# A change to a kernel

A Trainium2 kernel in Tile for eight cores. Each change is traced through the code before it is run; then its result is given, and at the end why.

## The inputs

From the reference program:

~~~python
kernel_name = 'mk_recurrent_d1_jaxref_r4_dbd21a'
_drawn_inputs = setup_float32
def setup_float32(seed: int=0):
    np.random.seed(seed)
    _w = jnp.asarray
    def _L0_attn_setup():
        import jax, jax.numpy as jnp
        import numpy as np
        K_FACTOR = 0.5
        key = jax.random.key(0)
        k1, k2, k3, k4 = jax.random.split(key, 4)
        B, S, H, I = (1, 512, 1024, 2752)
        x = jax.random.normal(k1, (B, S, H), dtype=jnp.float32)
        w_gate = jax.random.normal(k2, (I, H), dtype=jnp.float32) * 0.02
        w_up = jax.random.normal(k3, (I, H), dtype=jnp.float32) * 0.02
        w_down = jax.random.normal(k4, (H, I), dtype=jnp.float32) * 0.02
        return {'x': x, 'w_gate': w_gate, 'w_up': w_up, 'w_down': w_down}
    _L0_attn_in = _L0_attn_setup()
    def _L0_ffn_setup():
        import jax, jax.numpy as jnp
        import numpy as np
        D = 1024
        F = 2752
        B, S = (4, 512)
        key = jax.random.key(0)
        k_x, k_g, k_u, k_d = jax.random.split(key, 4)
        scale = 0.02
        return {'x': jax.random.normal(k_x, (B, S, D), dtype=jnp.float32), 'W_gate': jax.random.normal(k_g, (F, D), dtype=jnp.float32) * scale, 'W_up': jax.random.normal(k_u, (F, D), dtype=jnp.float32) * scale, 'W_down': jax.random.normal(k_d, (D, F), dtype=jnp.float32) * scale}
    _L0_ffn_in = _L0_ffn_setup()
    _d = {'L0_attn_x': _L0_attn_in['x'], 'L0_attn_w_gate': _L0_attn_in['w_gate'], 'L0_attn_w_up': _L0_attn_in['w_up'], 'L0_attn_w_down': _L0_attn_in['w_down'], 'L0_ffn_W_gate': _L0_ffn_in['W_gate'], 'L0_ffn_W_up': _L0_ffn_in['W_up'], 'L0_ffn_W_down': _L0_ffn_in['W_down']}
    _x0 = _d['L0_attn_x']
    _d['L0_attn_x'] = jax.random.normal(jax.random.fold_in(jax.random.key(0), 1), (4, 512, 1024), dtype=_x0.dtype)
    del _x0
    return _d
def setup_float32(seed=0):
    import zlib
    import numpy as np
    out = dict(_drawn_inputs(seed))
    spreads = {}
    factors = {}
    for name, (base, spread) in spreads.items():
        noise = np.random.default_rng([zlib.crc32(name.encode()), seed]).standard_normal(out[name].shape)
        drawn = base * np.exp(spread * noise) if base else spread * noise
        out[name] = jnp.asarray(drawn.astype(out[name].dtype))
    for name, factor in factors.items():
        out[name] = (out[name] * factor).astype(out[name].dtype)
    return out
def setup_inputs():
    return {k: jnp.asarray(v).astype(jnp.bfloat16) for k, v in setup_float32(0).items()}
~~~

## The kernel

This version passes the check below.

~~~python
import concourse.bass as bass
from concourse import mybir
from concourse.libnrt import PhysicalAddress, get_dma_mask_from_physical, logical_to_physical_core_id
from concourse.masks import make_identity
F32 = mybir.dt.float32
BF = mybir.dt.bfloat16
F16 = mybir.dt.float16
U16 = mybir.dt.uint16
A = mybir.AluOpType
AF = mybir.ActivationFunctionType
E = mybir.EngineType
ALL = ("core_a", "core_b", "hbm")
D = 1024
I = 2752
W = I // 8
KEEP = I - I // 2
NB = 22
NP = NB * 128
Q = I // 4
WIN = W - 32
REST = 88
PIECES = {
    0: ((0, 32), (32, 32), (64, 32), (96, 32), (128, 64), (192, 64), (256, 88)),
    1: ((0, 64), (64, 64), (128, 128), (256, 88)),
}
CHUNKS = ((0, 8), (8, 8), (16, 6))
STORES = ((0, 0, 512), (0, 512, 512), (1, 0, 256), (1, 256, 256), (1, 512, 256), (1, 768, 256))
ROUNDS = ((0, 0, 512), (0, 512, 512), (1, 0, 256), (1, 256, 256), (1, 512, 256), (1, 768, 128), (1, 896, 128))
RG = [list(range(8))]
MATS = ["L0_attn_w_gate", "L0_attn_w_up", "L0_ffn_W_gate", "L0_ffn_W_up", "L0_ffn_W_down", "L0_attn_w_down"]
def input_shard_spec():
    spec = {name: (ALL, None) for name in MATS if "W_gate" not in name and "W_up" not in name}
    spec["L0_attn_x"] = (("core_a", "core_b"), "hbm", None)
    return spec
def kernel(tc, ins, outs):
    nc = tc.nc
    x = ins["L0_attn_x"]
    out = outs[0]
    SYNC = mybir.DependencyInfo(mybir.DependencyClass.Sync, mybir.DependencyReason.DATA)
    with (
        tc.sbuf_pool(name="sb", bufs=1) as sb,
        tc.psum_pool(name="ps", bufs=1) as ps,
    ):
        ident = sb.tile([128, 128], BF, name="ident")
        make_identity(nc, ident[:])
        eps = sb.tile([128, 1], F32, name="eps")
        nc.vector.memset(eps[:], 1e-5)
        xs = sb.tile([128, 2, D], BF, name="xs")
        xnT = sb.tile([128, 2, 8, 128], BF, name="xnT")
        hT = sb.tile([128, 16, 256], BF, name="hT")
        hTr = sb.tile([128, 2, 128, 6], BF, name="hTr")
        hTa = sb.tile([128, 2, 128, NB], BF, name="hTa")
        sk = sb.tile([128, 4 * NP], BF, name="sk", tag="sk", bufs=1)
        s = [sk[:, t * NP:(t + 1) * NP] for t in range(2)]
        key = [sk[:, (2 + t) * NP:(3 + t) * NP].bitcast(F16) for t in range(2)]
        kb = [key[t].bitcast(U16) for t in range(2)]
        turned = [sk[:, (2 + t) * NP:(3 + t) * NP] for t in range(2)]
        send_a = sb.tile([128, 4 * I], BF, name="send_a", tag="sendA", bufs=1)
        hr = sb.tile([128, 2, 6 * 128], BF, name="hr")
        send_d = [sb.tile([128, NB * 128], BF, name=f"send_d{i}") for i in range(2)]
        nat = {}
        slots = {}
        last_tr = {}
        def by_rank(ap):
            return ap.rearrange("p (r f) -> p r f", r=8)
        def load_rows(m, a0, a1, engines=(nc.sync,), after=None):
            if m not in nat:
                nat[m] = sb.tile([128, 11 * 256], BF, name=f"nat{m}", tag="nat", bufs=2)
            w = ins[MATS[m]]
            if m < 2 and a1 - a0 == 1:
                r0 = 32 * a0 if a0 < 10 else WIN
                nc.sync.dma_start(out=nat[m][:, 256 * a0:256 * a1],
                                  in_=w[r0:r0 + 32, :].rearrange("i (b d) -> b i d", b=4))
                return
            for b in range(4):
                eng = engines[b * len(engines) // 4]
                part = nat[m][32 * b:32 * b + 32, :]
                cols = slice(256 * b, 256 * b + 256)
                if m == 5:
                    d_ = [eng.dma_start(out=part[:, 0:4 * Q].rearrange("i (a r k) -> i a r k", a=4, r=2)[:, :, r, :],
                                        in_=w[:, W * (4 * r + b):W * (4 * r + b + 1)].rearrange("(a i) k -> i a k", i=32))
                          for r in range(2)]
                elif m == 4:
                    o = part[:, 0:4 * Q].rearrange("i (a k) -> i a k", a=4)
                    d_ = [eng.dma_start(out=o[:, :, d0:d0 + dn], in_=w[:, s0:s0 + dn].rearrange("(a i) k -> i a k", i=32))
                          for d0, s0, dn in ((0, 512 * b, 512), (512, 2048 + 2 * REST * b, 2 * REST))]
                elif m >= 2:
                    wv = w[0:2048, :].rearrange("(u k) d -> k u d", u=8)
                    d_ = [eng.dma_start(out=part[:, 0:2 * D].rearrange("i (u d) -> i u d", u=8), in_=wv[bass.ds(offs[0], 32), :, cols])]
                    o = part[:, 2 * D:2 * D + 768].rearrange("i (a d) -> i a d", a=3)
                    rows = w[bass.ds(offs[1], REST), cols]
                    rows = bass.AP(rows.tensor, rows.offset, [[D, 32], [28 * D, 3], [1, 256]], runtime_checks=rows.runtime_checks)
                    d_.append(eng.dma_start(out=o, in_=rows))
                else:
                    v = part.rearrange("i (a d) -> i a d", a=11)
                    n = min(a1, 10)
                    d_ = []
                    if a0 < n:
                        d_.append(eng.dma_start(out=v[:, a0:n, :], in_=w[32 * a0:32 * n, cols].rearrange("(a i) d -> i a d", i=32)))
                    if a1 == 11:
                        d_.append(eng.dma_start(out=v[:, 10, :], in_=w[WIN:W, cols]))
                if after is not None:
                    for q in d_:
                        tc.add_manual_dep(q.ins, after.ins.name, SYNC, reason="load order")
        def send_ap(m, i):
            if m >= 4:
                k0, n = CHUNKS[i]
                return send_d[m - 4][:, k0 * 128:(k0 + n) * 128]
            if m >= 2:
                o = m * I + i * D
                return send_a[:, o:o + (D if i < 2 else 8 * REST)]
            off, w = PIECES[m][i]
            return send_a[:, m * I + off * 8:m * I + (off + w) * 8]
        def turn(m, i):
            if m == 5:
                k0, n = CHUNKS[i]
                iv = nat[m][:, 0:4 * Q].rearrange("p (a r k) -> p r a k", a=4, r=2)
                ov = send_d[1][:].rearrange("p (c r a d) -> p r a c d", r=2, a=4, d=32)
                c0, c1 = k0 // 2, min((k0 + n) // 2, 10)
                for r in range(2):
                    last_tr[m, i] = nc.vector.transpose(
                        ov[:, r, :, c0:c1, :], iv[:, r, :, 32 * c0:32 * c1].rearrange("p a (c i) -> p a c i", i=32))
                    if i == 2:
                        last_tr[m, i] = nc.vector.transpose(ov[:, r, :, 10, :], iv[:, r, :, WIN:W])
                return
            if m == 4:
                k0, n = CHUNKS[i]
                iv = nat[m][:, 0:4 * Q].rearrange("p (a k) -> p a k", a=4)
                ov = send_d[0][:].rearrange("p (c a d) -> p a c d", a=4, d=32)
                if i < 2:
                    last_tr[m, i] = nc.vector.transpose(
                        ov[:, :, k0:k0 + n, :], iv[:, :, 32 * k0:32 * (k0 + n)].rearrange("p a (c i) -> p a c i", i=32))
                    return
                for r in range(2):
                    o = 512 + REST * r
                    nc.vector.transpose(ov[:, :, 16 + r:20:2, :], iv[:, :, o:o + 64].rearrange("p a (c i) -> p a c i", i=32))
                    last_tr[m, i] = nc.vector.transpose(ov[:, :, 20 + r, :], iv[:, :, o + REST - 32:o + REST])
                return
            if m >= 2 and i == 2:
                sv = send_ap(m, i).rearrange("p (c f) -> p c f", c=8)
                nv = nat[m][:, 2 * D:2 * D + 768].rearrange("p (a c d) -> p a c d", a=3, c=8)
                for a in range(3):
                    last_tr[m, i] = nc.vector.transpose(sv[:, :, 28 * a:28 * a + 32], nv[:, a])
                return
            if m >= 2:
                sv = send_ap(m, i).rearrange("p (c b i) -> p b c i", c=8, b=4)
                nv = nat[m][:, 0:2 * D].rearrange("p (b j c d) -> p j b c d", b=4, j=2, c=8)[:, i]
                last_tr[m, i] = nc.vector.transpose(sv, nv)
                return
            off, w = PIECES[m][i]
            sv = send_ap(m, i).rearrange("p (c f) -> p c f", c=8)
            nv = nat[m][:].rearrange("p (a c d) -> p a c d", a=11, d=32)
            nfull = w // 32
            a0 = off // 32
            last_tr[m, i] = nc.vector.transpose(sv[:, :, 0:32 * nfull].rearrange("p c (a i) -> p a c i", i=32), nv[:, a0:a0 + nfull])
            if w % 32:
                last_tr[m, i] = nc.vector.transpose(sv[:, :, w - 32:w], nv[:, 10])
        def slot_tile(name):
            return sb.tile([128, 8 * D], BF, name=name, tag="slot", bufs=6)
        def width(m, i):
            if m >= 4:
                return CHUNKS[i][1] * 128
            return D if i < 2 else 8 * REST
        def send_piece(cc, k, sem):
            inc = cc.remote_dma_broadcast_einops(slots[k], send_ap(*k), remote_sem=sem, repeat="R p f -> S p R f")
            cc.wait_inc(sem, inc, acquire=[slots[k]])
        def gather(m):
            tiles = [slot_tile(f"slot{m}_{i}") for i in range(3)]
            for i in range(3):
                slots[m, i] = by_rank(tiles[i][:, 0:8 * width(m, i)])
            with tc.collective(replica_groups=RG, shared_outs=[u[:] for u in tiles], sems=3) as cc:
                for i in (2, 0, 1) if m < 4 else range(3):
                    send_piece(cc, (m, i), cc.sems[i])
        dump = [hTa[:, t].rearrange("p j k -> p (j k)") for t in range(2)]
        cand = sb.tile([128, 1], F32, name="cand")
        cnt = sb.tile([128, 1], F32, name="cnt")
        stp = sb.tile([128, 1], F32, name="stp")
        nb = sb.tile([128, 1], F32, name="nb")
        sm = sb.tile([128, 1], F32, name="sm")
        sg1 = sb.tile([128, 1], F32, name="sg1")
        thr = sb.tile([128, 2], F32, name="thr")
        half = sb.tile([128, 1], F32, name="half")
        its = [iter(range(15)), iter(range(15))]
        def constants():
            nc.vector.memset(cand[:], 16384.0)
            nc.vector.memset(nb[:], 0.5 - 16384.0)
            nc.vector.memset(half[:], 0.5 + NP - I)
            for t in range(2):
                nc.gpsimd.memset(hr[:, t, 4 * 128:6 * 128].rearrange("p (r i) -> p r i", i=32)[:, :, 0:8], 0.0)
            for v in s + kb:
                nc.gpsimd.memset(v[:, 10 * 256:NP].rearrange("p (r i) -> p r i", i=32)[:, :, 0:8], 0)
        def search_dve():
            it = next(its[0])
            step = 8192.0 / (1 << it)
            nc.vector.tensor_scalar(dump[0], kb[0], cand[:], None, A.is_ge, A.add, accum_out=cnt[:])
            if it < 14:
                nc.vector.tensor_scalar(stp[:], cnt[:], float(KEEP), 2 * step, A.is_ge, A.mult)
                nc.vector.scalar_tensor_tensor(cand[:], stp[:], -step, cand[:], A.add, A.add)
            else:
                nc.vector.tensor_scalar(stp[:], cnt[:], float(KEEP), -1.0, A.is_ge, A.add)
                nc.vector.tensor_tensor(thr[:, 0:1], stp[:], cand[:], A.add)
        def search_act():
            it = next(its[1])
            step = 8192.0 / (1 << it)
            nc.scalar.activation(dump[1], kb[1], AF.Sign, bias=nb[:], accum_out=sm[:])
            nc.scalar.activation(sg1[:], sm[:], AF.Sign, bias=half[:])
            if it < 14:
                nc.scalar.activation(nb[:], sg1[:], AF.Identity, bias=nb[:], scale=-step)
        def search_end():
            nc.vector.tensor_scalar(stp[:], sg1[:], 0.0, -0.5, A.is_gt, A.add)
            nc.vector.tensor_tensor(thr[:, 1:2], stp[:], nb[:], A.subtract)
        st = [sb.tile([128, 2, 6], F32, name=f"st{t}") for t in range(2)]
        mv = [sb.tile([128, 2], F32, name=f"mv{t}") for t in range(2)]
        rs = [sb.tile([128, 1], F32, name=f"rs{t}") for t in range(2)]
        xn = [sb.tile([128, D], BF, name=f"xn{t}", tag="xn", bufs=2) for t in range(2)]
        def ln_stats(t, j):
            nc.vector.bn_stats(st[t][:, j, :], xs[:, t, j * 512:(j + 1) * 512])
            if j == 0:
                return
            nc.vector.bn_aggr(mv[t][:], st[t][:].rearrange("p a b -> p (a b)"))
            nc.scalar.activation(rs[t][:], mv[t][:, 1:2], AF.Sqrt, bias=eps[:])
        def ln_apply(t):
            nc.vector.reciprocal(rs[t][:], rs[t][:])
            nc.vector.tensor_scalar(xn[t][:].rearrange("p (c b d) -> p b c d", b=4, d=32),
                                    xs[:, t, :].rearrange("p (b c d) -> p b c d", b=4, d=32),
                                    mv[t][:, 0:1], rs[t][:], A.subtract, A.mult)
        def x_transposes(t):
            for h in range(2):
                p = ps.tile([128, 4, 128], BF, name="tpx", tag="tp", bufs=2)
                for c in range(4):
                    nc.tensor.transpose(p[:, c, :], xn[t][:, (4 * h + c) * 128:(4 * h + c + 1) * 128], ident[:])
                o, v = xnT[:, t, 4 * h:4 * h + 4].bitcast(F32), p[:].bitcast(F32)
                nc.scalar.copy(o, v)
        def warm(n):
            p = ps.tile([128, 512], F32, name="warm", tag="mm", bufs=6)
            for i in range(n):
                nc.tensor.matmul(p[:, 0:128], lhsT=ident[:], rhs=ident[:], start=True, stop=True)
        def nop():
            pass
        def leave(m, off, w, r0, r1, t, p):
            pv = p[:, 0:(r1 - r0) * w].rearrange("p (r f) -> p r f", f=w)
            nf = w // 32
            def parts(ap):
                v = ap.rearrange("p (c r i) -> p r c i", r=8, i=32)
                yield v[:, r0:r1, off // 32:off // 32 + nf, :], pv[:, :, 0:32 * nf].rearrange("p r (c i) -> p r c i", i=32)
                if w % 32:
                    yield v[:, r0:r1, 10, 8:32], pv[:, :, 32 * nf:w]
            if m == 0:
                for o, v in parts(s[t]):
                    nc.scalar.activation(o, v, AF.Silu)
                for o, v in parts(key[t]):
                    ev[tuple(place)] = nc.scalar.activation(o, v, AF.Silu)
            else:
                for o, v in parts(s[t]):
                    ev[tuple(place)] = nc.vector.tensor_tensor(o, v, o, A.mult)
            fill()
        def hidden(m, i, ts=(0, 1), middle=None, held=None):
            off, w = PIECES[m][i]
            sv = slots[m, i].rearrange("p r (c f) -> p r c f", c=8)
            per = min(8, 512 // w)
            for r0 in range(0, 8, per):
                r1 = min(8, r0 + per)
                n = (r1 - r0) * w
                for t in ts:
                    p = ps.tile([128, 512], F32, name="mm", tag="mm", bufs=6)
                    for c in range(8):
                        if c == 4 and middle:
                            middle()
                        nc.tensor.matmul(p[:, 0:n], lhsT=xnT[:, t, c, :],
                                         rhs=sv[:, r0:r1, c, :], start=(c == 0), stop=(c == 7))
                    if held is None:
                        leave(m, off, w, r0, r1, t, p)
                    else:
                        held.append((m, off, w, r0, r1, t, p))
        def magnitudes(t):
            nc.vector.tensor_scalar(kb[t], kb[t], 0x7FFF, None, A.bitwise_and)
        def ffn(m, i):
            k0, n = CHUNKS[i]
            for q in range(0, n, 2):
                p = ps.tile([128, 512], F32, name="mm", tag="mm", bufs=6)
                for r in range(2):
                    for c in range(8):
                        nc.tensor.matmul(p[:, r * 256:(r + 1) * 256], lhsT=slots[m, i][:, q + r, c * 128:(c + 1) * 128],
                                         rhs=xnT[:, :, c, :], start=(c == 0), stop=(c == 7))
                hv = hT[:, k0 + q:k0 + q + 2, :].rearrange("p a b -> p (a b)")
                if m == 2:
                    ev[tuple(place)] = nc.scalar.activation(hv, p[:], AF.Silu)
                else:
                    ev[tuple(place)] = nc.vector.tensor_tensor(hv, p[:], hv, A.mult)
                fill()
        def ffn_rest(m):
            sv = slots[m, 2].rearrange("p r (c f) -> p r c f", c=8)
            for t in range(2):
                for r0, r1 in ((0, 5), (5, 8)):
                    n = (r1 - r0) * REST
                    p = ps.tile([128, 512], F32, name="mm", tag="mm", bufs=6)
                    for c in range(8):
                        nc.tensor.matmul(p[:, 0:n], lhsT=xnT[:, t, c, :],
                                         rhs=sv[:, r0:r1, c, :], start=(c == 0), stop=(c == 7))
                    pv = p[:, 0:n].rearrange("p (r f) -> p r f", f=REST)
                    v = hr[:, t].rearrange("p (c r i) -> p r c i", r=8, i=32)[:, r0:r1]
                    for o, q in ((v[:, :, 0:2, :], pv[:, :, 0:64].rearrange("p r (c i) -> p r c i", i=32)),
                                 (v[:, :, 2, 8:32], pv[:, :, 64:REST])):
                        if m == 2:
                            ev[tuple(place)] = nc.scalar.activation(o, q, AF.Silu)
                        else:
                            ev[tuple(place)] = nc.vector.tensor_tensor(o, q, o, A.mult)
                    fill()
        def mask(t, i):
            c = slice(i * NP // 2, (i + 1) * NP // 2)
            nc.vector.scalar_tensor_tensor(s[t][:, c], kb[t][:, c], thr[:, t:t + 1], s[t][:, c], A.is_ge, A.mult)
        def turn_blocks(dst, src):
            nc.vector.transpose(dst.rearrange("p (q j k) -> p k q j", q=4, j=32), src.rearrange("p (k q i) -> p k q i", q=4, i=32))
        def spread(dst, src):
            n = src.shape[2] // 4
            for e in range(4):
                for q in range(4):
                    b = (q + e) % 4
                    o = dst[32 * q:32 * q + 32, :, 32 * b:32 * b + 32, :].rearrange("p t j k -> p t (j k)")
                    v = src[32 * b:32 * b + 32, :, q * n:(q + 1) * n]
                    if e:
                        nc.sync.dma_start(out=o, in_=v)
                    else:
                        nc.scalar.copy(o.bitcast(F32), v.bitcast(F32))
        S0, S1 = search_dve, search_act
        def T(m, i):
            return lambda: turn(m, i)
        def late(m, i):
            def call():
                turn(m, i)
                tc.add_manual_dep(last_tr[m, i].ins, ev[tuple(place)].ins.name, SYNC, reason="send order")
            return call
        hrt = {}
        def flip_rest():
            hrt[0] = sb.tile([128, 11 * 256], BF, name="hrt", tag="nat", bufs=2)[:, 0:12 * 128].rearrange("p (t x) -> p t x", t=2)
            for t in range(2):
                turn_blocks(hrt[0][:, t], hr[:, t])
            spread(hTr, hrt[0])
        def flip(t):
            def call():
                turn_blocks(turned[t], s[t])
                spread(hTa[:, t:t + 1], turned[t].rearrange("p (t x) -> p t x", t=1))
            return call
        def M(t, i):
            return lambda: mask(t, i)
        plan = {
            (0, 4): [late(0, 6)], (0, 7): [T(1, 0)], (0, 11): [late(1, 1), T(1, 2), T(1, 3)],
            (1, 0): [S1], (1, 1): [T(2, 2)], (1, 2): [S1, S0], (1, 3): [T(2, 0)], (1, 4): [S1], (1, 5): [T(2, 1)],
            (1, 6): [S1, S0], (1, 8): [S1, S0], (1, 10): [S1, S0],
            (2, 0): [S1, T(3, 2)], (2, 1): [T(3, 0)], (2, 2): [S1], (2, 3): [T(3, 1)], (2, 4): [S1, S0], (2, 5): [S0],
            (2, 6): [S1, S0], (2, 7): [S0, T(4, 0)], (2, 8): [S1, S0], (2, 9): [T(4, 1), S0], (2, 10): [S1, S0], (2, 11): [T(4, 2)],
            (3, 0): [S1, S0], (3, 1): [S0], (3, 2): [S1, S0], (3, 3): [flip_rest], (3, 4): [S1, S0], (3, 5): [M(0, 0)],
            (3, 6): [M(0, 1), T(5, 0)], (3, 7): [search_end],
        }
        place = [0, 0]
        ev = {}
        def stage(m):
            place[:] = [m, 0]
        def fill():
            for call in plan.pop(tuple(place), []):
                call()
            place[1] += 1
        with tc.manual_schedule(engines={E.PE, E.DVE, E.Activation}):
            first = [slot_tile(f"first{u}") for u in range(6)]
            for m in range(2):
                for i, (off, w) in enumerate(PIECES[m]):
                    o = 64 * (off % 128)
                    slots[m, i] = by_rank(first[3 * m + off // 128][:, o:o + 64 * w])
            load_rows(0, 0, 1)
            for j in range(2):
                nc.sync.dma_start(out=xs[:, 0, j * 512:(j + 1) * 512], in_=x[0, 0:128, j * 512:(j + 1) * 512])
            load_rows(0, 1, 2)
            nc.sync.dma_start(out=xs[:, 1, :], in_=x[0, 128:256, :])
            load_rows(0, 2, 3)
            load_rows(0, 3, 4)
            with tc.collective(replica_groups=RG, shared_outs=[u[:] for u in first], sems=11) as cc:
                warm(36)
                turn(0, 0)
                send_piece(cc, (0, 0), cc.sems[0])
                ln_stats(0, 0)
                ln_stats(0, 1)
                turn(0, 1)
                send_piece(cc, (0, 1), cc.sems[1])
                load_rows(0, 4, 10, after=last_tr[0, 1])
                load_rows(0, 10, 11)
                ln_apply(0)
                x_transposes(0)
                warm(6)
                ln_stats(1, 0)
                ln_stats(1, 1)
                turn(0, 2)
                send_piece(cc, (0, 2), cc.sems[2])
                ln_apply(1)
                turn(0, 3)
                send_piece(cc, (0, 3), cc.sems[3])
                for i in range(4, 6):
                    turn(0, i)
                    send_piece(cc, (0, i), cc.sems[i])
                load_rows(1, 0, 11, after=last_tr[0, 5])
                stage(0)
                held = []
                hidden(0, 0, (0,), held=held)
                hidden(0, 1, (0,), held=held, middle=lambda: x_transposes(1))
                for group in held:
                    leave(*group)
                constants()
                hidden(0, 0, (1,))
                hidden(0, 1, (1,))
                hidden(0, 2)
                hidden(0, 3)
                send_piece(cc, (0, 6), cc.sems[6])
                pid = nc.sync.partition_id()
                offs = [32 * pid, 2 * REST * (pid % 4) + REST * (pid // 4) + 2048]
                load_rows(2, 0, 3, after=last_tr[0, 6])
                hidden(0, 4)
                send_piece(cc, (1, 0), cc.sems[7])
                hidden(0, 5)
                send_piece(cc, (1, 1), cc.sems[8])
                send_piece(cc, (1, 2), cc.sems[9])
                send_piece(cc, (1, 3), cc.sems[10])
                hidden(0, 6)
            magnitudes(1)
            magnitudes(0)
            stage(1)
            hidden(1, 0)
            hidden(1, 1)
            load_rows(3, 0, 3, after=ev[1, 2])
            hidden(1, 2)
            gather(2)
            hidden(1, 3)
            stage(2)
            ffn_rest(2)
            load_rows(4, 0, 4, after=ev[2, 0])
            gather(3)
            ffn(2, 0)
            ffn(2, 1)
            load_rows(5, 0, 4, after=ev[2, 8])
            stage(3)
            ffn_rest(3)
            ffn(3, 0)
            gather(4)
            ffn(3, 1)
            assert not plan
            flip(0)()
            turn(5, 1)
            mask(1, 0)
            mask(1, 1)
            turn(5, 2)
            gather(5)
            flip(1)()
            g = {}
            o16 = [sb.tile([128, D], BF, name=f"o16_{t}", tag="xn", bufs=2) for t in range(2)]
            ov = out[:, :, :].rearrange("a b d -> (a b) d").rearrange("(r t p) d -> t p r d", t=2, p=128)
            def down(m, lhs, cs, wn, p, ks):
                for k in ks:
                    j = k // 8
                    wv = slots[m, j].rearrange("p r (b d) -> p r b d", d=128)[:, cs // 128:(cs + wn) // 128, k - 8 * j, :]
                    nc.tensor.matmul(p[:, 0:wn], lhsT=lhs(k), rhs=wv, start=(k == 0), stop=(k == NB - 1))
            def acc():
                return ps.tile([128, 512], F32, name="mm", tag="mm", bufs=6)
            def ffn_down(jobs):
                ps_ = [acc() for _ in jobs]
                for (t, cs), p in zip(jobs, ps_):
                    down(4, lambda k: hT[:, k, t * 128:(t + 1) * 128], cs, 512, p, range(16))
                for (t, cs), p in zip(jobs, ps_):
                    down(4, lambda k: hTr[:, t, :, k - 16], cs, 512, p, range(16, NB))
                    g[t, cs] = sb.tile([128, 512], F32, name=f"g{t}_{cs}", tag="g", bufs=4)
                    nc.scalar.activation(g[t, cs][:], p[:], AF.Silu)
            def far(k, rank):
                return k + 2 if rank >= 4 and k >= len(ROUNDS) - 2 else k
            def attn_down(t, cs, wn):
                p = acc()
                down(5, lambda k: hTa[:, t, :, k], cs, wn, p, range(NB))
                hs = slice(cs, cs + wn)
                gv = g[t, cs // 512 * 512][:, cs % 512:cs % 512 + wn]
                nc.vector.tensor_tensor(gv, p[:, 0:wn], gv, A.mult)
                nc.vector.tensor_tensor(o16[t][:, hs], gv, xs[:, t, hs], A.add)
            ffn_down([(0, 0), (0, 512), (1, 0), (1, 512)])
            land = [sb.tile([128, 4 * NP], BF, name="land0", tag="sk", bufs=1),
                    sb.tile([128, 4 * I], BF, name="land1", tag="sendA", bufs=1)]
            recvs = [by_rank(land[t][:, 8 * c0:8 * (c0 + wid)]) for t, c0, wid in STORES]
            with tc.collective(replica_groups=RG, shared_outs=[land[0][:], land[1][:]], sems=len(ROUNDS) + 2) as cc:
                for t, cs, wn in ROUNDS:
                    attn_down(t, cs, wn)
                for arm in tc.SwitchCoreId([E.Pool, E.SP], n=128):
                    rank = arm.logical % 8
                    home = arm.logical - rank
                    masks = [get_dma_mask_from_physical(logical_to_physical_core_id(home + r), logical_to_physical_core_id(home))
                             for r in range(8)]
                    if rank == 0:
                        cc.wait_entry_barrier(synchronizes=[u[:] for u in land])
                    for recv, (t, s0, n) in zip(recvs, STORES):
                        parts = [(k, c0 - s0, w) for k, (u, c0, w) in enumerate(ROUNDS) if u == t and s0 <= c0 < s0 + n]
                        if rank:
                            pa = PhysicalAddress.from_phys(logical_to_physical_core_id(home), node_id=arm.pa.node_id)
                            for k, o, w in parts:
                                cc.remote_dma(recv[:, rank, o:o + w], o16[t][:, s0 + o:s0 + o + w], remote_sem=cc.sems[far(k, rank)],
                                              pid=pa.pnc, routing_id=pa.rid, dma_engine_mask=masks[rank])
                        else:
                            nc.sync.dma_start(out=ov[t][:, 0, s0:s0 + n], in_=o16[t][:, s0:s0 + n])
                            for r0, r1 in ((1, 4), (4, 8)) if s0 == 768 else ((1, 8),):
                                for k, o, w in parts:
                                    cc.wait_inc(cc.sems[far(k, r0)], sum(u.bit_count() for u in masks[r0:r1]), acquire=[recv[:, r0:r1, o:o + w]])
                                nc.sync.dma_start(out=ov[t][:, r0:r1, s0:s0 + n], in_=recv[:, r0:r1, :])
~~~

## The check

Each version is built for the chip and then run in the instruction-level simulator with its race detector on. The run must end, and the outputs must be finite and agree with the reference within bounds. A version can fail by a data race, a semaphore race, a deadlock, NaN or inf, wrong values, a read of memory that it has not written, or a refusal by the build. The simulator fills memory that was never written with NaN and refuses most reads of bytes that still belong to an earlier tile. Tile gives a tile its slot at its first write; tiles of one tag take their slots in the order in which the code first writes them, while other ready work may be reordered; a deadlock over slots is found when the kernel is built.

## Change 1, to the kernel above

~~~diff
--- before.py
+++ after.py
@@ -24,7 +24,7 @@
     1: ((0, 64), (64, 64), (128, 128), (256, 88)),
 }
 CHUNKS = ((0, 8), (8, 8), (16, 6))
-STORES = ((0, 0, 512), (0, 512, 512), (1, 0, 256), (1, 256, 256), (1, 512, 256), (1, 768, 256))
+STORES = ((0, 0, 512), (0, 512, 512), (1, 0, 256), (1, 256, 256), (1, 512, 256), (1, 768, 128), (1, 896, 128))
 ROUNDS = ((0, 0, 512), (0, 512, 512), (1, 0, 256), (1, 256, 256), (1, 512, 256), (1, 768, 128), (1, 896, 128))
 RG = [list(range(8))]
 MATS = ["L0_attn_w_gate", "L0_attn_w_up", "L0_ffn_W_gate", "L0_ffn_W_up", "L0_ffn_W_down", "L0_attn_w_down"]
@@ -467,7 +467,7 @@
                     g[t, cs] = sb.tile([128, 512], F32, name=f"g{t}_{cs}", tag="g", bufs=4)
                     nc.scalar.activation(g[t, cs][:], p[:], AF.Silu)
             def far(k, rank):
-                return k + 2 if rank >= 4 and k >= len(ROUNDS) - 2 else k
+                return k + 1 if rank >= 4 and k == len(ROUNDS) - 1 else k
             def attn_down(t, cs, wn):
                 p = acc()
                 down(5, lambda k: hTa[:, t, :, k], cs, wn, p, range(NB))
@@ -479,7 +479,7 @@
             land = [sb.tile([128, 4 * NP], BF, name="land0", tag="sk", bufs=1),
                     sb.tile([128, 4 * I], BF, name="land1", tag="sendA", bufs=1)]
             recvs = [by_rank(land[t][:, 8 * c0:8 * (c0 + wid)]) for t, c0, wid in STORES]
-            with tc.collective(replica_groups=RG, shared_outs=[land[0][:], land[1][:]], sems=len(ROUNDS) + 2) as cc:
+            with tc.collective(replica_groups=RG, shared_outs=[land[0][:], land[1][:]], sems=len(ROUNDS) + 1) as cc:
                 for t, cs, wn in ROUNDS:
                     attn_down(t, cs, wn)
                 for arm in tc.SwitchCoreId([E.Pool, E.SP], n=128):
@@ -498,7 +498,7 @@
                                               pid=pa.pnc, routing_id=pa.rid, dma_engine_mask=masks[rank])
                         else:
                             nc.sync.dma_start(out=ov[t][:, 0, s0:s0 + n], in_=o16[t][:, s0:s0 + n])
-                            for r0, r1 in ((1, 4), (4, 8)) if s0 == 768 else ((1, 8),):
+                            for r0, r1 in ((1, 4), (4, 8)) if s0 == 896 else ((1, 8),):
                                 for k, o, w in parts:
                                     cc.wait_inc(cc.sems[far(k, r0)], sum(u.bit_count() for u in masks[r0:r1]), acquire=[recv[:, r0:r1, o:o + w]])
                                 nc.sync.dma_start(out=ov[t][:, r0:r1, s0:s0 + n], in_=recv[:, r0:r1, :])
~~~

### Trace

1. The hunks, in order.
   - `STORES` splits its last entry `(1, 768, 256)` into `(1, 768, 128)` and `(1, 896, 128)`. This changes `recvs`, the store loop and the column slices of `land[1]`.
   - `far` now returns `k + 1` only for `rank >= 4 and k == 6`, where it returned `k + 2` for k of 5 or 6.
   - `sems` falls from 9 to 8.
   - The split into `((1, 4), (4, 8))` now happens at `s0 == 896` instead of 768.

2. Semaphore indices. `len(ROUNDS)` is 7, so k runs 0 to 6. For ranks 1 to 3, `far` gives 0 to 6. For ranks 4 to 7 it gives 0 to 5, and `6 + 1 = 7` for k = 6. The highest index is 7 and `sems=len(ROUNDS) + 1` is 8, so the indices 0 to 7 are each used. No index falls outside and none is left idle.

3. Does every round fall in exactly one store? The filter is `u == t and s0 <= c0 < s0 + n`.
   - Stores 0 and 1 (t 0, s0 0 and 512) take k = 0 and k = 1.
   - Stores 2 to 4 take k = 2, 3, 4.
   - `(1, 768, 128)` takes c0 = 768, giving `(5, 0, 128)`; 896 is not below 896.
   - `(1, 896, 128)` takes `(6, 0, 128)`.
   
   Each store now has one part with o = 0 and w = n, so every sent column lands and is stored once.

4. Receive layout. `recvs` uses `land[t][:, 8 * c0:8 * (c0 + wid)]`. Store 5 covers columns 6144 to 7168 of `land[1]`, store 6 covers 7168 to 8192. `4 * I` is 11008, so both fit. `by_rank` splits 1024 columns into r = 8, f = 128. `recv[:, rank, 0:128]` is the sender's destination, and the home core reads `recv[:, r0:r1, :]` of the same list. All arms use the same `recvs`, so both sides agree. The two regions are disjoint.

5. Waits against increments, on rank 0.
   - k = 0 to 4: `r0, r1 = 1, 8`, `far(k, 1) = k`; senders 1 to 7 use `far(k, rank) = k`. The count sums `masks[1:8]`, all the senders.
   - k = 5 (s0 = 768): the ternary now gives `((1, 8),)`. The wait is on sems[5] with `masks[1:8]`. Do ranks 4 to 7 raise sems[5]? `far(5, 4)`: 5 is not 6, so it is 5. They do. The sum matches.
   - k = 6 (s0 = 896): (1, 4) waits on `far(6, 1) = 6` with `masks[1:4]`; senders 1 to 3 raise sems[6]. (4, 8) waits on `far(6, 4) = 7` with `masks[4:8]`; senders 4 to 7 raise sems[7].
   
   Each semaphore has one wait at the full total of its senders. No partial sum can satisfy a wait with a different sender's increment, so the semaphore race closes here.

6. Does the acquire cover what each store reads? For k = 5 the acquire is `recv[:, 1:8, 0:128]`, followed by `in_=recv[:, 1:8, :]`, width 128. For k = 6 it is `recv[:, 1:4, 0:128]` then `recv[:, 4:8, 0:128]`, each before its own store. Row 0 of `recv` is never read, because rank 0 goes from `o16` directly. No unwritten byte is read.

7. Sources and outputs. The remote send reads `o16[t][:, s0 + o:s0 + o + w]`: columns 768:896 for k = 5 and 896:1024 for k = 6, the same absolute columns as before. `attn_down` wrote each as one round `(1, 768, 128)`, `(1, 896, 128)`. The local store `ov[t][:, 0, s0:s0 + n]` is now two DMAs of 128 columns; each depends on its own round's `o16` write. Output slices 768:896 and 896:1024 with ranks 0, 1 to 7, and 0, 1 to 3, 4 to 7 tile the rows without overlap.

8. DMA form. `ov[t][:, 1:8, 768:896]` is p, r, d with a 128-element run of 256 bytes; the source is 128 partitions by 7 by 128, partition first. The Trainium skill (DMA: Bandwidth & Descriptors) puts runs below 512 bytes in the read-modify-write class. Is that a hazard between adjacent column stores? It names this as a line-rate minimum, while its lost-write warnings concern accumulating DMAs and a destination named twice. The base's k = 5 and k = 6 remote sends already carried 256-byte runs into neighbouring columns. Row descriptors number 128 × 7, far below 65,535 per engine.

9. Order and progress. Rank 0 waits k = 0 to 6 in order on the SP queue, and the senders issue in that same order, so no wait depends on a later one. The entry barrier is still reached once, with both `land` tiles. Removing the four-way waits at 768, together with the new `far`, takes away both the raises on sems 7 for k = 5 and their waits together, so no raise is left unconsumed. `masks[r]` counts are unchanged per send: one DMA per rank per round as before. The loop order of the local store for 896 now follows the wait on k = 5, which only delays it.

10. Slots and space. `land0` and `land1` keep shape, tag and bufs. PSUM and compute are untouched, so space does not move.

11. Forecast. No fault was met. The riskiest new access is the read of `recv[:, 1:8, :]` for store 768 behind a single wait; `far(5, rank) = 5` for all senders and the sum over `masks[1:8]` close it. Left unseen is how the collective handles eight semaphores, though the passing code shows counts of 3, 9 and 11. A pass is expected.

Verdict before the run: it passes the check (chance of passing: 95 in 100).

### Result

The version passed the check.

## Why change 1 passed

A near version deadlocked:

~~~text
concourse.bass_interp.DeadlockException: Deadlock detected!
 Core 0 deadlocked waiting for Sem97 (barrier_Pool_Activation_PE_DVE_SP_release), sem=0 is_ge 1 in instruction I-6194
 Core 0 deadlocked waiting for Sem97 (barrier_Pool_Activation_PE_DVE_SP_release), sem=0 is_ge 1 in instruction I-6196
~~~

From that version to this one:

~~~diff
--- before.py
+++ after.py
@@ -468,5 +468,5 @@
                     nc.scalar.activation(g[t, cs][:], p[:], AF.Silu)
             def far(k, rank):
-                return k + 2 if rank >= 4 and k >= len(ROUNDS) - 2 else k
+                return k + 1 if rank >= 4 and k == len(ROUNDS) - 1 else k
             def attn_down(t, cs, wn):
                 p = acc()
@@ -480,5 +480,5 @@
                     sb.tile([128, 4 * I], BF, name="land1", tag="sendA", bufs=1)]
             recvs = [by_rank(land[t][:, 8 * c0:8 * (c0 + wid)]) for t, c0, wid in STORES]
-            with tc.collective(replica_groups=RG, shared_outs=[land[0][:], land[1][:]], sems=len(ROUNDS) + 2) as cc:
+            with tc.collective(replica_groups=RG, shared_outs=[land[0][:], land[1][:]], sems=len(ROUNDS) + 1) as cc:
                 for t, cs, wn in ROUNDS:
                     attn_down(t, cs, wn)
~~~

The split is safe only if, for each wait, every sender in `masks[r0:r1]` raises the semaphore named by `far(k, r0)`. The weak place is k = 5. Store 768 now has a single group, `((1, 8),)`, so rank 0 announces on `far(5, 1)`, which is 5, the sum of all seven masks. `return k + 1 if rank >= 4 and k == len(ROUNDS) - 1 else k` sends ranks 4 to 7 to 5 as well, so the sum is met. For k = 6 the groups (1, 4) and (4, 8) use 6 and 7, matching their senders.

The near version kept `k >= len(ROUNDS) - 2`. There ranks 4 to 7 raise 7 for k = 5, while rank 0 still expects all seven masks on 5, where only ranks 1 to 3 arrive. Here `cc.wait_inc` itself holds no engine. The store that reads the acquired `recv[:, r0:r1, o:o + w]` waits for the count, and every announced count is waited for at the kernel's end. That count never comes. The message shows Core 0 stuck on the release of an all-engine barrier and does not name the slot; by the code, the count on `cc.sems[5]` is the only announced one that falls short, and the lines that differ in the passing version complete it. The rule comes from the code and from the settled behaviour of `wait_inc`.

The trace in hindsight. The forecast was right. Step 5 decided it: it computed `far(5, 4)` as 5 and matched it to `masks[1:8]`, the very pairing that the near version breaks. Step 9 is loose in "Rank 0 waits k = 0 to 6 in order on the SP queue": the `cc.wait_inc` calls execute nothing, and the later accesses to the acquired bytes wait, so the store DMAs carry the waits. Its "four-way waits at 768" counts rightly: before the change that store had two groups, (1, 4) and (4, 8), and two parts in each, so four announced counts on semaphores 5 to 8. The remaining numbers recount correctly. The doubt in step 11 about eight semaphores is settled by the run. What step 8 says of 256-byte runs on the chip is not run.

To carry over. When stores or their sender groups are regrouped, recompute for each wait the semaphore that every sender in the group raises, and check that the announced sum counts exactly those senders.
